# A change to a kernel

A Trainium2 kernel in Tile. Each change is traced through the code before it is run; then its result is given, and at the end why.

## The inputs

From the reference program:

~~~python
kernel_name = 'mk_macaron_d1_jaxref_r4_1d248c'
_drawn_inputs = setup_inputs
def setup_inputs(seed: int=0):
    np.random.seed(seed)
    _w = jnp.asarray
    def _L0_attn_setup():
        import jax, jax.numpy as jnp
        import numpy as np
        import math
        B, S, D = (4, 512, 256)
        H = 16
        HD = D // H
        DL = 64
        LAMBDA_DECAY = 0.01
        key = jax.random.key(seed)
        ks = jax.random.split(key, 8)
        sc = lambda fan_in: 1.0 / math.sqrt(fan_in)
        return {'x': jax.random.normal(ks[0], (B, S, D), dtype=jnp.float32), 'W_q': jax.random.normal(ks[1], (D, D), dtype=jnp.float32) * sc(D), 'W_k': jax.random.normal(ks[2], (D, D), dtype=jnp.float32) * sc(D), 'W_v': jax.random.normal(ks[3], (D, D), dtype=jnp.float32) * sc(D), 'W_o': jax.random.normal(ks[4], (D, D), dtype=jnp.float32) * sc(D), 'W_down_kv': jax.random.normal(ks[5], (D, DL), dtype=jnp.float32) * sc(D), 'W_up_k': jax.random.normal(ks[6], (DL, D), dtype=jnp.float32) * sc(DL), 'W_up_v': jax.random.normal(ks[7], (DL, D), dtype=jnp.float32) * sc(DL)}
    _L0_attn_in = _L0_attn_setup()
    def _L0_ffn_setup():
        import jax, jax.numpy as jnp
        import numpy as np
        EMBED = 256
        NUM_EXPERTS = 8
        TOP_K = 2
        key = jax.random.key(seed)
        ks = jax.random.split(key, 6)
        scale = EMBED ** (-0.5)
        return {'x': jax.random.normal(ks[0], (4, 1024, EMBED), jnp.float32), 'router_w': jax.random.normal(ks[1], (EMBED, NUM_EXPERTS), jnp.float32) * scale, 'router_b': jnp.zeros((NUM_EXPERTS,), jnp.float32), 'we_gate': jax.random.normal(ks[2], (NUM_EXPERTS, EMBED, EMBED), jnp.float32) * scale, 'we_up': jax.random.normal(ks[3], (NUM_EXPERTS, EMBED, EMBED), jnp.float32) * scale, 'we_down': jax.random.normal(ks[4], (NUM_EXPERTS, EMBED, EMBED), jnp.float32) * scale}
    _L0_ffn_in = _L0_ffn_setup()
    _d = {'L0_attn_x': _L0_attn_in['x'], 'L0_attn_W_q': _L0_attn_in['W_q'], 'L0_attn_W_k': _L0_attn_in['W_k'], 'L0_attn_W_v': _L0_attn_in['W_v'], 'L0_attn_W_o': _L0_attn_in['W_o'], 'L0_attn_W_down_kv': _L0_attn_in['W_down_kv'], 'L0_attn_W_up_k': _L0_attn_in['W_up_k'], 'L0_attn_W_up_v': _L0_attn_in['W_up_v'], 'L0_ffn_router_w': _L0_ffn_in['router_w'], 'L0_ffn_router_b': _L0_ffn_in['router_b'], 'L0_ffn_we_gate': _L0_ffn_in['we_gate'], 'L0_ffn_we_up': _L0_ffn_in['we_up'], 'L0_ffn_we_down': _L0_ffn_in['we_down']}
    _x0 = _d['L0_attn_x']
    _d['L0_attn_x'] = jax.random.normal(jax.random.fold_in(jax.random.key(seed), 1), (16, 1024, 256), dtype=_x0.dtype)
    del _x0
    return _d
def setup_inputs(seed=0):
    import zlib
    import numpy as np
    out = dict(_drawn_inputs(seed))
    spreads = {'L0_ffn_router_b': (0.0, 0.1)}
    factors = {}
    for name, (base, spread) in spreads.items():
        noise = np.random.default_rng([zlib.crc32(name.encode()), seed]).standard_normal(out[name].shape)
        drawn = base * np.exp(spread * noise) if base else spread * noise
        out[name] = jnp.asarray(drawn.astype(out[name].dtype))
    for name, factor in factors.items():
        out[name] = (out[name] * factor).astype(out[name].dtype)
    return out
~~~

## The kernel

This version passes the check below. Parts that the changes do not touch are left out, as marked.

~~~python
from collections import deque
from contextlib import ExitStack
import numpy as np
import concourse.bass as bass
import concourse.tile as tile
from concourse import mybir
from concourse.bass import IndirectOffsetOnAxis, ds
F32 = mybir.dt.float32
F32R = mybir.dt.float32r
I32 = mybir.dt.int32
AF = mybir.ActivationFunctionType
ALU = mybir.AluOpType
AX = mybir.AxisListType
PSUM = bass.MemoryType.PSUM
DRAM = bass.MemoryType.DRAM
PE = mybir.EngineType.PE
P = 128
D = 256
E = 8
S = 1024
H = 16
HD = 16
LAM = 0.01
EPS = 1e-5
VW = HD + 1
def constants():
    k = np.arange(P)
    nt = ntiles(max(CHUNKS))
    ti = np.broadcast_to(np.arange(nt, dtype=np.float32)[None, :, None], (1, nt, E)).reshape(1, nt * E)
    i = np.arange(S, dtype=np.float64) - S // 2
    tab = np.stack([np.exp(LAM * i), np.exp(-LAM * i)])
    dd = np.exp(-2 * LAM * np.maximum(k[:, None] - k[None, :], 0))
    c = np.arange(2 * S - P)
    return {
        "c_ident": np.eye(P, dtype=np.float32),
        "c_tri": (k[:, None] < k[None, :]).astype(np.float32),
        "c_ti": np.ascontiguousarray(ti),
        "c_decay": tab.astype(np.float32),
        "c_diag": dd.astype(np.float32),
        "c_toep": (np.exp(-LAM * np.abs(k[:, None] - (c[None, :] - (S - P)))) / 16).astype(np.float32),
        "c_blk": (k[:, None] // HD == k[None, :] // HD).astype(np.float32),
    }
class InOrder:
    def __init__(self, tc, eng):
        self.tc, self.eng = tc, eng
    def __getattr__(self, nm):
        f = getattr(self.eng, nm)
        def g(*a, **k):
            r = f(*a, **k)
            self.tc.keep_in_program_order(r)
            return r
        return g
def ntiles(ct):
    return (2 * ct) // P + E - 1
class Moe:
    def __init__(self, tc, ctx, ins, chunks, tag, xs, ys):
        self.tc, self.nc, self.ins, self.chunks, self.tag = tc, tc.nc, ins, chunks, tag
        self.xs, self.ys = xs, ys
        self.info = {}
        nc = tc.nc
        self.pe, self.ve, self.ac, self.gp = (InOrder(tc, e) for e in (nc.tensor, nc.vector, nc.scalar, nc.gpsimd))
        mk = lambda n, b, **k: ctx.enter_context(tc.tile_pool(name=n + tag, bufs=b, **k))
        self.cp = mk("cp", 1)
        self.px = mk("px", 5)
        self.pn = mk("pn", 9)
        self.pr = mk("pr", 2)
        self.p3 = mk("p3", 3)
        self.p4 = mk("p4", 4)
        self.pc = mk("pc", 2)
        self.ps_t = mk("ps_t", 3, space=PSUM)
        self.ps_g = mk("ps_g", 2, space=PSUM)
        self.ps_y = mk("ps_y", 1, space=PSUM)
        self.ps_r = mk("ps_r", 2, space=PSUM)
        cp = self.cp
        t = tag
        self.ident = cp.tile([P, P], F32, name="ident" + t)
        nc.sync.dma_start(self.ident, ins["c_ident"])
        self.tri = cp.tile([P, P], F32, name="tri" + t)
        nc.sync.dma_start(self.tri, ins["c_tri"])
        self.ones = cp.tile([P, P], F32, name="ones" + t)
        nc.vector.memset(self.ones, 1.0)
        self.rw = cp.tile([P, 2, E], F32, name="rw" + t)
        nc.sync.dma_start(self.rw, ins["L0_ffn_router_w"].rearrange("(k p) e -> p k e", p=P))
        self.rb = cp.tile([P, E], F32, name="rb" + t)
        nc.sync.dma_start(self.rb, ins["L0_ffn_router_b"].unsqueeze(0).to_broadcast([P, E]))
        nt = ins["c_ti"].shape[1] // E
        self.ti = cp.tile([1, nt, E], F32, name="ti" + t)
        nc.sync.dma_start(self.ti.rearrange("p n e -> p (n e)"), ins["c_ti"])
        self.desc = cp.tile([P, E], F32, name="desc" + t)
        for e in range(E):
            nc.vector.memset(self.desc[:, e : e + 1], float(E - e))
        self.mhalf = cp.tile([P, 4], F32, name="mhalf" + t)
        nc.vector.memset(self.mhalf, -0.5)
        self.W1 = cp.tile([P, E, 2, 2, 512], F32R, name="W1" + t)
        self.W2 = cp.tile([P, E, 2, 2, D], F32R, name="W2" + t)
    def load_weights(self):
        nc = self.nc
        ins = self.ins
        W1f = self.W1.rearrange("p e h k n -> p (e h k n)")
        W2f = self.W2.rearrange("p e h k n -> p (e h k n)")
        self.W1f, self.W2f = W1f, W2f
        for e in range(E):
            wa = self.pn.tile([P, 4, D], F32, name="xn" + self.tag)
            for j, nm in enumerate(("L0_ffn_we_gate", "L0_ffn_we_up")):
                nc.scalar.dma_start(
                    wa.rearrange("p (k j) n -> p k j n", j=2)[:, :, j, :], ins[nm][e].rearrange("(k p) n -> p k n", p=P)
                )
            wb = self.pn.tile([P, 4, D], F32, name="xn" + self.tag)
            nc.scalar.dma_start(wb[:, 0:2], ins["L0_ffn_we_down"][e].rearrange("(k p) n -> p k n", p=P))
            for src, dst in (
                (wa.rearrange("p (k j) n -> p k (j n)", j=2), self.W1[:, e]),
                (wb[:, 0:2], self.W2[:, e]),
            ):
                self.ac.activation(dst[:, 0], src, AF.Copy)
                self.ve.tensor_tensor(dst[:, 1], src, dst[:, 0].bitcast(F32), ALU.subtract)
            yield
    def n_route(self, c):
        return self.chunks[c][1] // 256 + 8
    def routed(self, c, xin):
        yield from self.route(c, xin)
        yield from self.slots(c)
    def n_routed(self, c):
        return self.n_route(c) + 14
    def n_scatter(self, c):
        return self.chunks[c][1] // 128
    def n_combine(self, c):
        return self.chunks[c][1] // 128 + 5
    def route(self, c, xin):
        nc = self.nc
        c0, ct = self.chunks[c]
        G = ct // P
        t = self.tag
        MG = max(n for _, n in self.chunks) // P
        lg = self.pr.tile([P, MG, E], F32, name="lg" + t)[:, :G]
        xts, xns, mvs, rss, xTs = {}, [], {}, {}, {}
        def load(u):
            r0 = c0 + (u // 2) * 512
            xts[u] = self.px.tile([P, 2, D], F32, name="xt" + t)
            nc.sync.dma_start(xts[u], xin[r0 : r0 + 512, :].rearrange("(p a) d -> p a d", a=4)[:, (u % 2) * 2 : (u % 2) * 2 + 2])
        def stats(u):
            st = self.p3.tile([P, 2, 6], F32, name="st" + t)
            mv = self.p4.tile([P, 2, 2], F32, name="mv" + t)
            for a in range(2):
                self.ve.bn_stats(st[:, a], xts[u][:, a])
                self.ve.bn_aggr(mv[:, a], st[:, a])
            ve = self.p4.tile([P, 2], F32, name="ve" + t)
            self.ve.tensor_scalar(ve, mv[:, :, 1], EPS, None, ALU.add)
            rs = self.p4.tile([P, 2], F32, name="rs" + t)
            self.gp.tensor_tensor(rs, ve, self.mhalf[:, :2], ALU.pow)
            mvs[u], rss[u] = mv, rs
        def norm(u):
            if u % 2 == 0:
                xns.append(self.pn.tile([P, 4, D], F32, name="xn" + t))
            mv, rs = mvs.pop(u), rss.pop(u)
            for a in range(2):
                self.ve.tensor_scalar(
                    xns[-1][:, (u % 2) * 2 + a], xts[u][:, a], mv[:, a, 0:1], rs[:, a : a + 1], ALU.subtract, ALU.mult
                )
        def trans(u):
            tp = self.ps_t.tile([P, 4, P], F32, name="tp" + t)
            for a in range(2):
                for k in range(2):
                    self.pe.transpose(tp[:, a * 2 + k], xns[u // 2][:, (u % 2) * 2 + a, k * P : k * P + P], self.ident)
            xTs[u] = self.p3.tile([P, 4, P], F32, name="xT" + t, bufs=3)
            self.ac.activation(xTs[u], tp, AF.Copy)
        def logits(u):
            xT = xTs.pop(u)
            lp = self.ps_r.tile([P, 2, E], F32, name="lp" + t, tag="rr" + t)
            for a in range(2):
                for k in range(2):
                    self.pe.matmul(lp[:, a], xT[:, a * 2 + k], self.rw[:, k], start=(k == 0), stop=(k == 1), skip_group_check=True)
            self.ve.tensor_tensor(lg[:, u * 2 : u * 2 + 2], lp, self.rb.unsqueeze(1).to_broadcast([P, 2, E]), ALU.add)
        self.info[c] = (lg, xns)
        yield from pipe(ct // 256, [(load, 0), (stats, 2), (norm, 4), (trans, 5), (logits, 7)])
    def slots(self, c):
        nc, tc = self.nc, self.tc
        ct = self.chunks[c][1]
        G = ct // P
        NT = ntiles(ct)
        t = self.tag
        pr = self.pr
        MG = max(n for _, n in self.chunks) // P
        MNT = ntiles(max(n for _, n in self.chunks))
        lg, xns = self.info[c]
        V = self.ve
        f3 = lambda nm, tag=None: pr.tile([P, MG, E], F32, name=nm + t, tag=(tag or nm) + t, bufs=1)[:, :G]
        f2 = lambda nm, dt=F32, b=1: pr.tile([P, MG], dt, name=nm + t, bufs=b)[:, :G]
        f1 = lambda nm, dt=F32: pr.tile([P, E], dt, name=nm + t, bufs=1)
# ... lines 189 to 193 left out
        for j in range(2):
# ... lines 195 to 202 left out
            V.tensor_tensor(o, eq, bc(fm), ALU.is_equal)
            oh.append(o)
            ms.append(m)
            if j == 0:
                l2 = f3("l2")
                V.scalar_tensor_tensor(l2, o, -3.0e38, lg, ALU.mult, ALU.add)
                src = l2
            yield
        dm = f2("dm")
        V.tensor_tensor(dm, ms[1], ms[0], ALU.subtract)
        ex = f2("ex")
        self.ac.activation(ex, dm, AF.Exp)
        den = f2("den")
        V.tensor_scalar(den, ex, 1.0, 2.0, ALU.add, ALU.mult)
        w1 = f2("w1", F32, 4)
        w2 = f2("w2", F32, 4)
        V.reciprocal(w1, den)
        V.tensor_tensor(w2, w1, ex, ALU.mult)
        ohs = f3("ohs")
        V.tensor_tensor(ohs, oh[0], oh[1], ALU.add)
        yield
        pre = self.ps_r.tile([P, MG, E], F32, name="pre" + t, tag="rr" + t)[:, :G]
        self.pe.matmul(pre, self.tri, ohs, start=True, stop=True)
        cnt = self.ps_r.tile([P, MG, E], F32, name="cnt" + t, tag="rr" + t)[:, :G]
# ... lines 227 to 233 left out
        while s < G:
            a, b = sc[cur], sc[1 - cur]
            V.tensor_copy(b[:, :s], a[:, :s])
            V.tensor_tensor(b[:, s:], a[:, s:], a[:, : G - s], ALU.add)
            cur = 1 - cur
            s *= 2
            yield
        inc = sc[cur]
        pos = f3("pos")
        V.tensor_tensor(pos, inc, cs, ALU.subtract)
        V.tensor_tensor(pos, pos, pre, ALU.add)
        ni = f1("ni", I32)
        V.tensor_scalar(ni, inc[:, G - 1], float(P - 1), None, ALU.add)
        ni2 = f1("ni2", I32)
        V.tensor_single_scalar(ni2, ni, 7, ALU.arith_shift_right)
# ... lines 249 to 251 left out
        for j, s in enumerate((1, 2, 4)):
            a, b = ca[j], ca[j + 1]
            V.tensor_copy(b[:, :s], a[:, :s])
            V.tensor_tensor(b[:, s:], a[:, s:], a[:, : E - s], ALU.add)
        end = ca[3]
        base = f1("base")
        V.tensor_tensor(base, end, tl, ALU.subtract)
        V.tensor_scalar(base, base, float(P), None, ALU.mult)
        V.tensor_tensor(pos, pos, bg(base), ALU.add)
        yield
        sl = []
        for j in range(2):
            pj = f3("pj", "eq")
            V.tensor_tensor(pj, oh[j], pos, ALU.mult)
            sf = f2("sf")
            V.tensor_reduce(sf, pj, AX.X, ALU.add)
            si = f2(f"slot{j}", I32, 4)
            V.tensor_copy(si, sf)
            sl.append(si)
            yield
        cmp = pr.tile([1, MNT, E], F32, name="cmp" + t, bufs=1)[:, :NT]
        V.tensor_tensor(cmp, self.ti[:, :NT], end[0:1].unsqueeze(1).to_broadcast([1, NT, E]), ALU.is_ge)
        ef = pr.tile([1, MNT], F32, name="ef" + t, bufs=1)[:, :NT]
        V.tensor_reduce(ef, cmp, AX.X, ALU.add)
        ei = pr.tile([1, MNT, 2], I32, name="ei" + t, bufs=3)[:, :NT]
        V.tensor_scalar(ei[:, :, 0], ef, float(E - 1), 2048.0, ALU.min, ALU.mult)
        V.tensor_scalar(ei[:, :, 1], ef, float(E - 1), 1024.0, ALU.min, ALU.mult)
        yield
        self.info[c] = (sl, w1, w2, ei, xns)
    def scatter(self, c):
        nc, tc = self.nc, self.tc
        ct = self.chunks[c][1]
        sl, xns = self.info[c][0], self.info[c][4]
        xs = self.xs[c % 2]
        grp = f"sc{self.tag}{c}"
        first = True
        for g in range(ct // 512):
            for a in range(4):
                for j in range(2):
                    col = g * 4 + a
                    r = nc.gpsimd.indirect_dma_start(
                        out=xs[0 : ntiles(ct) * P, :],
                        out_offset=IndirectOffsetOnAxis(ap=sl[j][:, col : col + 1], axis=0),
                        in_=xns[g][:, a, :],
                        in_offset=None,
                    )
                    if not first:
                        tc.declare_no_dep(r.ins, group=grp, reason="slots are distinct")
                    tc.add_to_no_dep_group(grp, r.ins)
                    first = False
                yield
    def experts(self, c):
        nc = self.nc
        t = self.tag
        _, ct = self.chunks[c]
        NT = ntiles(ct)
        ei = self.info[c][3]
# ... lines 309 to 311 left out
        def load(i):
            n = min(2, NT - i)
            x = self.p3.tile([P, 2, D], F32, name="xe" + t, bufs=2)
            nc.sync.dma_start(x[:, :n], xs[i * P : (i + n) * P, :].rearrange("(a p) d -> p a d", p=P))
            for j in range(n):
                xl[i + j] = x[:, j]
        def split(src, nm):
            hi = self.p3.tile([P, 2, P], F32R, name=nm + "h" + t, bufs=2)
            lo = self.p3.tile([P, 2, P], F32R, name=nm + "l" + t, bufs=2)
            self.ac.activation(hi, src, AF.Copy)
            self.ve.tensor_tensor(lo, src, hi.bitcast(F32), ALU.subtract)
            return hi, lo
        def tpx(i):
            tp = self.ps_t.tile([P, 4, P], F32, name="tp" + t)[:, :2]
            x = xl.pop(i)
            for k in range(2):
                self.pe.transpose(tp[:, k], x[:, k * P : k * P + P], self.ident)
            st[i] = [split(tp, "x")]
        def mm(ps, hl, wf, off, n):
            hi, lo = hl
            seq = [(hi, 0, 0), (hi, 0, 1), (hi, 1, 0), (hi, 1, 1), (lo, 0, 0), (lo, 0, 1)]
            for q, (s, w, k) in enumerate(seq):
                self.pe.matmul(
                    ps, s[:, k], wf[:, ds(off + (w * 2 + k) * n, n)], start=(q == 0), stop=(q == 5)
                )
        def gu(i):
            o1 = regs[i, 0]
            ps = self.ps_g.tile([P, 512], F32, name="gu" + t)
            mm(ps, st[i][0], self.W1f, o1, 512)
            sg = self.p3.tile([P, D], F32, name="sg" + t)
            self.ac.activation(sg, ps[:, :D], AF.Silu)
            self.ve.tensor_tensor(sg, ps[:, D:], sg, ALU.mult)
            st[i].append(sg)
        def tph(i):
            tp = self.ps_t.tile([P, 4, P], F32, name="tp" + t)[:, :2]
            for k in range(2):
                self.pe.transpose(tp[:, k], st[i][1][:, k * P : k * P + P], self.ident)
            st[i].append(split(tp, "h"))
        def dn(i):
            o2 = regs[i, 1]
            ps = self.ps_y.tile([P, D], F32, name="yp" + t)
            mm(ps, st[i][2], self.W2f, o2, D)
            y = self.p3.tile([P, D], F32, name="y" + t)
            self.ac.activation(y, ps, AF.Copy)
            nc.sync.dma_start(ys[i * P : (i + 1) * P, :], y)
            del st[i]
# ... lines 358 to 360 left out
        def rl(i):
            for j in range(2):
                regs[i, j] = nc.values_load(
                    ei[0:1, i, j : j + 1], engines=[PE], min_val=0, max_val=7 * (2048, 1024)[j],
                    skip_runtime_bounds_check_because="the expert number is clamped on chip")
        for i in range(-1, NT + 2):
            if i % 2 == 1 and i + 3 < NT:
# ... lines 368 to 375 left out
            if 0 <= i - 2 < NT:
                dn(i - 2)
            yield
    def combine(self, c, xin, xout):
        nc = self.nc
        t = self.tag
        c0, ct = self.chunks[c]
        sl, w1, w2 = self.info[c][:3]
        ys = self.ys[c % 2]
        xts, yts = {}, {}
        def gather(n):
            if n % 2 == 0:
                r0 = c0 + (n // 4) * 512
                xts[n // 2] = self.pc.tile([P, 2, D], F32, name="xc" + t, bufs=4)
                nc.sync.dma_start(xts[n // 2], xin[r0 : r0 + 512, :].rearrange("(p a) d -> p a d", a=4)[:, n % 4 : n % 4 + 2])
            for j in range(2):
                yts[n, j] = self.pc.tile([P, D], F32, name=f"yt{j}" + t, bufs=6)
                self.gp.indirect_dma_start(
                    out=yts[n, j][:, :], out_offset=None, in_=ys[0 : ntiles(ct) * P, :],
                    in_offset=IndirectOffsetOnAxis(ap=sl[j][:, n : n + 1], axis=0),
                )
        def add(n):
            xt = xts[n // 2]
            for j, w in enumerate((w1, w2)):
                self.ve.scalar_tensor_tensor(xt[:, n % 2], yts.pop((n, j)), w[:, n : n + 1], xt[:, n % 2], ALU.mult, ALU.add)
            if n % 2 == 1:
                r0 = c0 + (n // 4) * 512
                o = xout[r0 : r0 + 512, :].rearrange("(p a) d -> p a d", a=4)
                nc.sync.dma_start(o[:, n % 4 - 1 : n % 4 + 1], xt)
        yield from pipe(ct // P, [(gather, 0), (add, 5)])
def pipe(n, stages):
    for i in range(n + stages[-1][1]):
        for f, lag in reversed(stages):
            if 0 <= i - lag < n:
                f(i - lag)
        yield
def drain(gen):
    for _ in gen:
        pass
def weave(main, n, others):
    done = [0] * len(others)
    for i, _ in enumerate(main):
        f = (i + 1) / n
        for k, (g, m, a, b) in enumerate(others):
            while done[k] < m * min(1.0, (f - a) / (b - a)):
                done[k] += 1
                next(g, None)
    for g, *_ in others:
        drain(g)
def chain(*gens):
    for g in gens:
        yield from g
def moe(tc, ins, xin, xout, chunks, tag, xs, ys, fresh):
    nc = tc.nc
    with ExitStack() as ctx:
        m = Moe(tc, ctx, ins, chunks, tag, xs, ys)
        n = len(chunks)
        def prefill(k, r0, r1):
            for r in range(r0, r1, 512):
                e = min(512, r1 - r) // P
                nc.sync.dma_start(xs[k][r : r + e * P, :].rearrange("(a p) d -> p a d", p=P), z[:, :e])
        rows = [ntiles(x) * P for _, x in chunks]
        r0 = m.route(0, xin)
        next(r0)
        if fresh:
            z = m.pn.tile([P, 4, D], F32, name="xn" + tag)
            nc.vector.memset(z, 0.0)
            prefill(0, 0, rows[0])
        weave(r0, m.n_route(0), [(m.load_weights(), 8, 0.0, 1.0)])
        drain(m.slots(0))
        weave(m.scatter(0), m.n_scatter(0), [(m.routed(1, xin), m.n_routed(1), 0.0, 1.0)])
        if fresh:
            prefill(1, 0, max(rows[1::2]))
            prefill(0, rows[0], max(rows[0::2]))
        for c in range(n):
            others = []
            if c + 1 < n:
                others.append((m.scatter(c + 1), m.n_scatter(c + 1), 0.0, 0.93))
            if c > 0:
                others.append((m.combine(c - 1, xin, xout), m.n_combine(c - 1), 0.0, 0.93))
            if c + 2 < n:
                others.append((m.routed(c + 2, xin), m.n_routed(c + 2), 0.05, 0.95))
            weave(m.experts(c), ntiles(chunks[c][1]) + 3, others)
        drain(m.combine(n - 1, xin, xout))
class Attn:
    def __init__(self, tc, ctx, ins, nb, xin, xout, tag="B"):
        self.tc, self.nc, self.ins, self.nb, self.xin, self.xout = tc, tc.nc, ins, nb, xin, xout
        nc = tc.nc
        self.pe = InOrder(tc, nc.tensor)
        mk = lambda n, b, **k: ctx.enter_context(tc.tile_pool(name=n + tag, bufs=b, **k))
        self.cp = cp = mk("cp", 1)
        self.t1 = mk("t1", 1)
        self.t2 = mk("t2", 2)
        self.pp = mk("pp", 6)
        self.dp = mk("dp", 2, space=DRAM)
        self.ps_s = mk("ps_s", 3, space=PSUM)
        self.ps_o = mk("ps_o", 1, space=PSUM)
        self.ps_m = mk("ps_m", 1, space=PSUM)
        L = lambda n: ins["L0_attn_" + n]
        self.ident = cp.tile([P, P], F32, name="identB")
        nc.sync.dma_start(self.ident, ins["c_ident"])
        self.diag = cp.tile([P, P], F32, name="diagB")
        nc.sync.dma_start(self.diag, ins["c_diag"])
        self.mhalf = cp.tile([P, 2], F32, name="mhalfB")
        nc.vector.memset(self.mhalf, -0.5)
        self.tab = cp.tile([P, 2, S], F32, name="tabB")
        for v in range(2):
            nc.sync.dma_start(self.tab[:, v], ins["c_decay"][1 - v : 2 - v, :].to_broadcast([P, S]))
        def split(dst_h, dst_l, src):
            nc.scalar.activation(dst_h, src, AF.Copy)
            nc.vector.tensor_tensor(dst_l, src, dst_h.bitcast(F32), ALU.subtract)
        def wload(nm, src_ap, shape, scale=None):
            st = self.t1.tile(shape, F32, name="wst", tag="ah")
            nc.sync.dma_start(st, src_ap)
            if scale is not None:
                nc.scalar.mul(st, st, scale)
            hi = cp.tile(shape, F32R, name=nm + "h")
            lo = cp.tile(shape, F32R, name=nm + "l")
            split(hi, lo, st)
            return hi, lo
        r = lambda ap: ap.rearrange("(k p) n -> p k n", p=P)
        self.wq = wload("wq", r(L("W_q")), [P, 2, D], 1.0 / 16)
        self.wo = wload("wo", r(L("W_o")), [P, 2, D])
        self.up = []
        for nm in ("W_up_k", "W_up_v"):
            st = self.t1.tile([P, 2, D], F32, name="wst", tag="ah")[:, 0]
            nc.sync.dma_start(st[0:64], L(nm))
            nc.sync.dma_start(st[64:128], L(nm))
            hi = cp.tile([P, D], F32R, name=nm + "h")
            lo = cp.tile([P, D], F32R, name=nm + "l")
            split(hi, lo, st)
            self.up.append((hi, lo))
        wk = self.t1.tile([P, 2, D], F32, name="wst", tag="ah")
        wv = self.t1.tile([P, 2, D], F32, name="wst2", tag="al")
        nc.sync.dma_start(wk, r(L("W_k")))
        nc.sync.dma_start(wv, r(L("W_v")))
        nc.vector.tensor_tensor(wk, wk, wv, ALU.add)
        wkT = self.t1.tile([P, 2, D], F32, name="wst2", tag="al")
        for m in range(2):
            tp = self.ps_m.tile([P, 512], F32, name="m")
# ... lines 516 to 518 left out
        wd = self.t1.tile([P, 2, 2, 64], F32, name="wd", tag="ah")
        for j in range(2):
            nc.sync.dma_start(wd[:, :, j, :], r(L("W_down_kv")))
        hi = cp.tile([P, 2, P], F32R, name="wlh")
        lo = cp.tile([P, 2, P], F32R, name="wll")
        self.wl = (hi, lo)
        for d in range(2):
            tp = self.ps_m.tile([P, 512], F32, name="m")
# ... lines 527 to 529 left out
        self.V = [cp.tile([P, 8, H, VW], F32, name=f"V{i}") for i in range(2)]
        for v in self.V:
            nc.gpsimd.memset(v[:, :, :, HD : HD + 1], 1.0)
        self.Q = [[cp.tile([P, 2, S], F32R, name=f"Q{i}{a}") for a in range(2)] for i in range(2)]
        self.K = [[cp.tile([P, 2, S], F32R, name=f"K{i}{a}") for a in range(4)] for i in range(2)]
# ... lines 535 to 537 left out
        self.O = self.ps_o.tile([P, 512], F32, name="O")
# ... lines 539 to 541 left out
    def prep(self, b):
        nc, ins = self.nc, self.ins
        dq = self.dp.tile([2, H, HD, 2, S], F32, name="dq")
        dk = self.dp.tile([H, 2, HD, 2, S], F32, name="dk")
        self.st[b] = (dq, dk)
        V = self.V[b % 2]
        mm = self.pe.matmul
        for hf in range(2):
            xT = {}
            xh = self.t1.tile([P, 2, 512], F32R, name="xTh")
            xl = self.t1.tile([P, 2, 512], F32R, name="xTl")
            xs = []
            for t2 in range(2):
                T = hf * 4 + t2 * 2
                x = self.t2.tile([P, 2, D], F32, name="xb")
                r0 = b * S + T * P
                nc.sync.dma_start(x, self.xin[r0 : r0 + 256, :].rearrange("(a p) d -> p a d", p=P))
                stt = self.t2.tile([P, 2, 6], F32, name="stt")
                mv = self.t2.tile([P, 2, 2], F32, name="mv")
# ... lines 561 to 563 left out
                rs = self.t2.tile([P, 2], F32, name="rs")
                nc.vector.tensor_scalar(rs, mv[:, :, 1], EPS, None, ALU.add)
                rs2 = self.t2.tile([P, 2], F32, name="rs2")
                nc.gpsimd.tensor_tensor(rs2, rs, self.mhalf, ALU.pow)
                xs.append((x, mv, rs2))
                yield
            for t2 in range(2):
                x, mv, rs2 = xs[t2]
                for a in range(2):
                    nc.vector.tensor_scalar(x[:, a], x[:, a], mv[:, a, 0:1], rs2[:, a : a + 1], ALU.subtract, ALU.mult)
                tp = self.ps_m.tile([P, 512], F32, name="m").rearrange("p (k a c) -> p k a c", k=2, a=2)
# ... lines 575 to 580 left out
                nc.vector.tensor_tensor(xl[:, :, c], tv, xh[:, :, c].bitcast(F32), ALU.subtract)
                yield
            cols = slice(hf * 512, hf * 512 + 512)
            def rows(ps, dst, m):
                ys = []
                for v in range(2):
                    y = self.t2.tile([P, 512], F32, name="yq")
                    nc.vector.tensor_tensor(y, ps, self.tab[:, v if dst is dq else 1 - v, cols], ALU.mult)
                    ys.append(y)
                for v in range(2):
                    z = self.t2.tile([P, 2, 512], F32R, name="yz")
                    nc.vector.tensor_copy(z[:, 0], ys[v])
                    (nc.gpsimd if v else nc.vector).tensor_tensor(z[:, 1], ys[v], z[:, 0].bitcast(F32), ALU.subtract)
                    if dst is dq:
                        nc.sync.dma_start(
                            dq[:, m * 8 : m * 8 + 8, :, v, cols].rearrange("l h c s -> (h c) l s"), z.bitcast(F32)
# ... lines 597 to 600 left out
            for m in range(2):
                ps = self.ps_m.tile([P, 512], F32, name="m")
# ... lines 603 to 607 left out
                rows(ps, dq, m)
                yield
                yield
            ps = self.ps_m.tile([P, 512], F32, name="m")
            wh, wl = self.wl
# ... lines 613 to 615 left out
            lat = self.t1.tile([P, 512], F32R, name="lat")
            nc.vector.tensor_copy(lat, ps)
            nc.vector.tensor_tensor(lat[64:128], ps[64:128], lat[64:128].bitcast(F32), ALU.subtract)
            yield
            for m in range(2):
                ps = self.ps_m.tile([P, 512], F32, name="m")
                for i in range(2):
                    mm(ps, self.up[0][i][:, m * P : m * P + P], lat, start=(i == 0), stop=(i == 1))
                rows(ps, dk, m)
                yield
                yield
            for t2 in range(2):
                ps = self.ps_m.tile([P, 512], F32, name="m")
# ... lines 629 to 632 left out
                T = hf * 4 + t2 * 2
                nc.vector.tensor_copy(V[:, T : T + 2, :, 0:HD], ps.rearrange("p (a h c) -> p a h c", a=2, h=H))
                yield
    def load(self, b, g):
        nc = self.nc
# ... lines 638 to 650 left out
    def s_unit(self, b, g, hf, T):
# ... lines 652 to 656 left out
        for a in range(2):
            sp = self.ps_s.tile([P, 2, 512], F32, name="s")
# ... lines 659 to 667 left out
            pt = self.pp.tile([P, 2, 512], F32, name="p")
# ... lines 669 to 671 left out
    def av_unit(self, b, g, hf, T, pts):
        nc = self.nc
        V = self.V[b % 2]
        for j in range(4):
            self.pe.matmul(
                self.O[32 * j : 32 * j + VW, :], V[:, T, g * 4 + j, :], pts[j // 2][:, j % 2, :],
                start=(T == 0), stop=(T == 7), skip_group_check=True, tile_position=(0, 32 * j),
            )
    def norm(self, b, g, hf):
        nc = self.nc
        osb = self.t2.tile([P, 512], F32, name="osb")
        nc.vector.tensor_copy(osb, self.O)
        if b not in self.att:
            self.att[b] = self.t1.tile([P, 8, D], F32, name="att")
        att = self.att[b]
        def piece():
            tp = self.ps_m.tile([P, 512], F32, name="m")
            for q in range(4):
                self.pe.transpose(tp[:, q * P : q * P + P], osb[:, q * P : q * P + P], self.ident)
            tv = tp.rearrange("p (q h c) -> p q h c", q=4, h=4)
            rc = self.t2.tile([P, 4, 4], F32, name="rc")
            nc.vector.reciprocal(rc, tv[:, :, :, HD])
            nc.vector.tensor_tensor(
                att[:, hf * 4 : hf * 4 + 4, g * 64 : g * 64 + 64].rearrange("p q (h c) -> p q h c", h=4),
                tv[:, :, :, 0:HD], rc.unsqueeze(3).to_broadcast([P, 4, 4, HD]), ALU.mult,
            )
        return piece
    def finish(self, b):
# ... lines 700 to 702 left out
        for t2 in range(4):
            T = t2 * 2
            tp = self.ps_m.tile([P, 512], F32, name="m")
# ... lines 706 to 708 left out
            ah = self.t1.tile([P, 512], F32R, name="ah", tag="ah")
            al = self.t1.tile([P, 512], F32R, name="al", tag="al")
            nc.vector.tensor_copy(ah, tp)
            nc.vector.tensor_tensor(al, tp, ah.bitcast(F32), ALU.subtract)
            xr = self.t2.tile([P, 2, D], F32, name="xr")
# ... lines 714 to 716 left out
            ps = self.ps_m.tile([P, 512], F32, name="m")
# ... lines 718 to 725 left out
    LAG = 2
    def run(self):
# ... lines 728 to 747 left out
        def av(now):
            b, g, hf, T, pts = pend.popleft()
            self.av_unit(b, g, hf, T, pts)
            if T == 7:
                jobs.append((now + 2, self.norm(b, g, hf)))
                if g == 3 and hf == 1:
                    jobs.append((now + 2, self.finish(b)))
# ... lines 755 to 772 left out
        while step(n + 10):
            pass
def attention(tc, ins, xin, xout, nb):
    with ExitStack() as ctx:
        Attn(tc, ctx, ins, nb, xin, xout).run()
def score_guard(tc, ins, pool):
    nc = tc.nc
    with ExitStack() as c:
        sp = c.enter_context(tc.tile_pool(name="gs", bufs=1))
        pp = c.enter_context(tc.tile_pool(name="gps", bufs=2, space=PSUM))
        L = lambda n: ins["L0_attn_" + n]
        r = lambda ap: ap.rearrange("(k p) n -> p k n", p=P)
        ident = sp.tile([P, P], F32, name="g_id")
        blk = sp.tile([P, P], F32, name="g_blk")
        ones = sp.tile([P, P], F32, name="g_ones")
# ... lines 788 to 791 left out
        for n in ("W_q", "W_k", "W_v"):
            w[n] = sp.tile([P, 2, D], F32, name="g_" + n)
            nc.sync.dma_start(w[n], r(L(n)))
        wd = sp.tile([P, 2, 64], F32, name="g_wd")
        nc.sync.dma_start(wd, r(L("W_down_kv")))
        up = sp.tile([64, 2, D], F32, name="g_up")
# ... lines 798 to 801 left out
        wT = sp.tile([P, 2, D], F32, name="g_wT")
        for m in range(2):
            tp = pp.tile([P, 512], F32, name="gp")
# ... lines 805 to 807 left out
        tp = pp.tile([P, 512], F32, name="gp")
        for m in range(2):
            nc.tensor.matmul(tp[:64, :D], wd[:, m], wT[:, m], start=(m == 0), stop=(m == 1))
        latT = sp.tile([64, D], F32, name="g_latT")
        nc.vector.tensor_copy(latT, tp[:64, :D])
        M = sp.tile([P, 2, 2, D], F32, name="g_M")
        for k in range(2):
            tp = pp.tile([P, 512], F32, name="gp")
            nc.tensor.matmul(tp, latT[:, k * P : k * P + P], up.rearrange("p j n -> p (j n)"), start=True, stop=True)
            nc.vector.tensor_copy(M[:, k].rearrange("p j n -> p (j n)"), tp)
        st = sp.tile([P, 3], F32, name="g_st")
        G = [sp.tile([P, P], F32, name=f"g_G{i}") for i in range(2)]
        for m in range(2):
            ms = slice(m * P, m * P + P)
            for i, a in enumerate((w["W_q"], M[:, :, 0])):
                tp = pp.tile([P, 512], F32, name="gp")
# ... lines 824 to 826 left out
            r1 = sp.tile([P, P], F32, name="g_r1")
            r2 = sp.tile([P, P], F32, name="g_r2")
            for dst, (a, b) in ((r1, (0, 1)), (r2, (1, 0))):
                tp = pp.tile([P, 512], F32, name="gp")
                nc.tensor.matmul(tp[:, :P], G[a], G[b], start=True, stop=True)
                nc.vector.tensor_copy(dst, tp[:, :P])
            nc.vector.tensor_tensor(r1, r1, r2, ALU.mult)
            rs = sp.tile([P, 2], F32, name="g_rs")
            nc.vector.memset(rs, 0.0)
            nc.vector.tensor_reduce(rs[:, 0:1], r1, AX.X, ALU.add)
            tp = pp.tile([P, 512], F32, name="gp")
            nc.tensor.matmul(tp[:, :2], blk, rs, start=True, stop=True)
            nc.vector.tensor_scalar(st[:, m : m + 1], tp[:, 0:1], 250.0, None, ALU.is_le)
        sq = sp.tile([P, 2, D], F32, name="g_sq")
        nc.vector.tensor_tensor(sq, M[:, :, 1], M[:, :, 1], ALU.mult)
        rs = sp.tile([P, 2], F32, name="g_rs")
        nc.vector.memset(rs, 0.0)
        nc.vector.tensor_reduce(rs[:, 0:1], sq.rearrange("p k n -> p (k n)"), AX.X, ALU.add)
        tp = pp.tile([P, 512], F32, name="gp")
        nc.tensor.matmul(tp[:, :2], ones, rs, start=True, stop=True)
        nc.vector.tensor_scalar(st[:, 2:3], tp[:, 0:1], 1.0e10, None, ALU.is_le)
        tp = pp.tile([P, 512], F32, name="gp")
        nc.tensor.matmul(tp[:, :3], ones, st, start=True, stop=True)
        tot = sp.tile([1, 1], F32, name="g_tot")
        nc.vector.tensor_reduce(tot, tp[0:1, :3], AX.X, ALU.add)
        flag = pool.tile([1, 1], I32, name="g_flag")
        nc.vector.tensor_scalar(flag, tot, 3.0 * P - 0.5, None, ALU.is_lt)
    return flag
def general_attention(tc, ins, xin, xout, nb):
    nc = tc.nc
    with ExitStack() as ctx:
        mk = lambda n, b, **k: ctx.enter_context(tc.tile_pool(name=n + "G", bufs=b, **k))
        cp = mk("cp", 1)
        t2 = mk("t2", 2)
        ps = mk("ps", 2, space=PSUM)
        pss = mk("pss", 2, space=PSUM)
        L = lambda n: ins["L0_attn_" + n]
        r = lambda ap: ap.rearrange("(k p) n -> p k n", p=P)
        def ld(nm, shape, src):
            t = cp.tile(shape, F32, name="G_" + nm)
            nc.sync.dma_start(t, src)
            return t
        ident = ld("id", [P, P], ins["c_ident"])
        toep = ld("toep", [P, 2 * S - P], ins["c_toep"])
# ... lines 871 to 874 left out
        mhalf = cp.tile([P, 8], F32, name="G_mh")
        nc.vector.memset(mhalf, -0.5)
        nc.vector.tensor_tensor(wk, wk, wv, ALU.add)
        wT = cp.tile([P, 2, D], F32, name="G_wT")
        for m in range(2):
            tp = ps.tile([P, 512], F32, name="gp")
# ... lines 881 to 883 left out
        wl = cp.tile([P, 2, 64], F32, name="G_wl")
        for d in range(2):
            tp = ps.tile([P, 512], F32, name="gp")
# ... lines 887 to 889 left out
        with tc.For_i(0, nb * S, S) as row:
            x = cp.tile([P, 8, D], F32, name="G_x")
            nc.sync.dma_start(x, xin[ds(row, S), :].rearrange("(t p) d -> p t d", p=P))
            xn = cp.tile([P, 8, D], F32, name="G_xn")
            xnT = cp.tile([P, 2, S], F32, name="G_xnT")
            att = cp.tile([P, 8, D], F32, name="G_att")
            st = cp.tile([P, 8, 6], F32, name="G_st")
            mv = cp.tile([P, 8, 2], F32, name="G_mv")
            ve = cp.tile([P, 8], F32, name="G_ve")
            rs = cp.tile([P, 8], F32, name="G_rs")
            for t in range(8):
                nc.vector.bn_stats(st[:, t], x[:, t])
                nc.vector.bn_aggr(mv[:, t], st[:, t])
            nc.vector.tensor_scalar(ve, mv[:, :, 1], EPS, None, ALU.add)
            nc.gpsimd.tensor_tensor(rs, ve, mhalf, ALU.pow)
            for t in range(8):
                nc.vector.tensor_scalar(xn[:, t], x[:, t], mv[:, t, 0:1], rs[:, t : t + 1], ALU.subtract, ALU.mult)
                tp = ps.tile([P, 512], F32, name="gp")
                for k in range(2):
                    nc.tensor.transpose(tp[:, k * P : k * P + P], xn[:, t, k * P : k * P + P], ident)
                nc.vector.tensor_copy(xnT[:, :, t * P : t * P + P], tp[:, :D].rearrange("p (k c) -> p k c", k=2))
            lat = cp.tile([64, S], F32, name="G_lat")
            for hf in range(2):
                c = slice(hf * 512, hf * 512 + 512)
                tp = ps.tile([P, 512], F32, name="gp")
# ... lines 915 to 917 left out
            with tc.For_i(0, D, HD) as col:
                wq = t2.tile([P, 2, HD], F32, name="G_wq")
                nc.sync.dma_start(wq, r(L("W_q")[:, ds(col, HD)]))
                uk = t2.tile([64, HD], F32, name="G_uk")
                nc.sync.dma_start(uk, L("W_up_k")[:, ds(col, HD)])
                uv = t2.tile([64, HD], F32, name="G_uv")
                nc.sync.dma_start(uv, L("W_up_v")[:, ds(col, HD)])
                q = t2.tile([HD, S], F32, name="G_q")
                k_ = t2.tile([HD, S], F32, name="G_k")
                v = t2.tile([P, 8, HD], F32, name="G_v")
                o = t2.tile([P, 8, HD], F32, name="G_o")
                for hf in range(2):
                    c = slice(hf * 512, hf * 512 + 512)
                    tp = ps.tile([P, 512], F32, name="gp")
# ... lines 932 to 934 left out
                    tp = ps.tile([P, 512], F32, name="gp")
                    nc.tensor.matmul(tp[:HD], uk, lat[:, c], start=True, stop=True)
                    nc.vector.tensor_copy(k_[:, c], tp[:HD])
                for t in range(8):
                    tp = ps.tile([P, 512], F32, name="gp")
                    nc.tensor.matmul(tp[:, :HD], lat[:, t * P : t * P + P], uv, start=True, stop=True)
                    nc.vector.tensor_copy(v[:, t], tp[:, :HD])
                for t in range(8):
                    sc = t2.tile([P, S], F32, name="G_sc")
                    for hf in range(2):
                        c = slice(hf * 512, hf * 512 + 512)
                        tp = pss.tile([P, 512], F32, name="gs")
# ... lines 947 to 949 left out
                    mx = t2.tile([P, 1], F32, name="G_mx")
                    nc.vector.tensor_reduce(mx, sc, AX.X, ALU.max)
                    nc.vector.tensor_scalar(sc, sc, mx, None, ALU.subtract)
                    nc.scalar.activation(sc, sc, AF.Exp)
                    sm = t2.tile([P, 1], F32, name="G_sm")
                    nc.vector.tensor_reduce(sm, sc, AX.X, ALU.add)
                    rc = t2.tile([P, 1], F32, name="G_rc")
                    nc.vector.reciprocal(rc, sm)
                    pt = t2.tile([P, 8, P], F32, name="G_pt")
                    for j in range(2):
                        tp = pss.tile([P, 512], F32, name="gs")
# ... lines 961 to 963 left out
                    op = ps.tile([P, 512], F32, name="gp")
                    for j in range(8):
                        nc.tensor.matmul(op[:, :HD], pt[:, j], v[:, j], start=(j == 0), stop=(j == 7))
                    nc.vector.tensor_scalar(o[:, t], op[:, :HD], rc, None, ALU.mult)
                nc.vector.tensor_copy(att[:, :, ds(col, HD)], o)
            for t in range(8):
                tp = ps.tile([P, 512], F32, name="gp")
                for k in range(2):
                    nc.tensor.transpose(tp[:, k * P : k * P + P], att[:, t, k * P : k * P + P], ident)
                aT = t2.tile([P, 2, P], F32, name="G_aT")
                nc.vector.tensor_copy(aT.rearrange("p k c -> p (k c)"), tp[:, :D])
                tp = ps.tile([P, 512], F32, name="gp")
                for k in range(2):
                    nc.tensor.matmul(tp[:, :D], aT[:, k], wo[:, k], start=(k == 0), stop=(k == 1))
                nc.vector.tensor_tensor(x[:, t], tp[:, :D], x[:, t], ALU.add)
            nc.sync.dma_start(xout[ds(row, S), :].rearrange("(t p) d -> p t d", p=P), x)
CHUNKS = (1024, 2048, 4096, 4096, 3072, 2048)
def spans(sizes):
    out, o = [], 0
    for n in sizes:
        out.append((o, n))
        o += n
    return out
def build(tc, ins, out):
    nc = tc.nc
    nt, nb = out.shape[0], out.shape[0] // S
    with ExitStack() as ctx:
        dp = ctx.enter_context(tc.tile_pool(name="xd", bufs=1, space=DRAM))
        fp = ctx.enter_context(tc.tile_pool(name="fl", bufs=1))
        x1 = dp.tile([nt, D], F32, name="x1")
        x2 = dp.tile([nt, D], F32, name="x2")
        flag = score_guard(tc, ins, fp)
        R = max(ntiles(c) for c in CHUNKS) * P
        xs = [dp.tile([R, D], F32, name=f"xs{i}") for i in range(2)]
        ys = [dp.tile([R, D], F32, name=f"ys{i}") for i in range(2)]
        moe(tc, ins, ins["L0_attn_x"], x1, spans(CHUNKS), "A", xs, ys, True)
        attention(tc, ins, x1, x2, nb)
        rv = nc.values_load(
            flag[0:1, 0:1], min_val=0, max_val=1, skip_runtime_bounds_check_because="it is the result of a comparison"
        )
        with tc.If(rv != 0):
            general_attention(tc, ins, x1, x2, nb)
        moe(tc, ins, x2, out, spans(CHUNKS), "C", xs, ys, False)
_INS = [
    "L0_attn_x", "L0_attn_W_q", "L0_attn_W_k", "L0_attn_W_v", "L0_attn_W_o", "L0_attn_W_down_kv", "L0_attn_W_up_k",
    "L0_attn_W_up_v", "L0_ffn_router_w", "L0_ffn_router_b", "L0_ffn_we_gate", "L0_ffn_we_up", "L0_ffn_we_down",
]
def kernel(**inputs):
    import concourse.bacc as bacc
    from concourse.bass_utils import run_bass_kernel_spmd
    x = np.ascontiguousarray(inputs["L0_attn_x"])
    arrays = {n: np.ascontiguousarray(inputs[n]) for n in _INS}
# ... lines 1016 to 1018 left out
    ins = {
        n: nc.dram_tensor("in_" + n, a.shape, mybir.dt.from_np(a.dtype), kind="ExternalInput").ap()
        for n, a in arrays.items()
    }
    out = nc.dram_tensor("out_x", arrays["L0_attn_x"].shape, F32, kind="ExternalOutput").ap()
    with tile.TileContext(nc) as tc:
        build(tc, ins, out)
    r = run_bass_kernel_spmd(nc, [{"in_" + n: a for n, a in arrays.items()}], core_ids=[0])
    return r.results[0]["out_x"].reshape(x.shape)
~~~

## The check

Each version is built for the chip and then run in the instruction-level simulator with its race detector on. The run must end, and the outputs must be finite and agree with the reference within bounds. A version can fail by a data race, a semaphore race, a deadlock, NaN or inf, wrong values, a read of memory that it has not written, or a refusal by the build. The simulator fills memory that was never written with NaN and refuses most reads of bytes that still belong to an earlier tile. Tile gives a tile its slot at its first write; tiles of one tag take their slots in the order in which the code first writes them, while other ready work may be reordered; a deadlock over slots is found when the kernel is built. The race detector takes semaphore waits and drains, with what follows from them, as order. Queue order serves between TensorE's matmuls and transposes, except in the row-tile case below; on another engine it does not order a compute instruction's write after an earlier compute instruction's read, whatever the distance. It also counts as data races, when nothing orders them, two engines on one PSUM bank and 32-partition quadrant, reads included; two matmuls from different row tiles of one tiling mode into one bank and quadrant; and two Pool instructions in which different Q7 cores both read or both write the same 16 partitions, the cores being counted from each operand's start partition. A wait on an engine's compute instruction covers its earlier compute instructions. Most reads of SBUF or PSUM bytes last written under another tensor's name are refused, padding included.

## Change 1, to the kernel above

~~~diff
--- before.py
+++ after.py
@@ -14,6 +14,7 @@
 PSUM = bass.MemoryType.PSUM
 DRAM = bass.MemoryType.DRAM
 PE = mybir.EngineType.PE
+NO_SYNC = mybir.DependencyInfo(mybir.DependencyClass.NoSync, mybir.DependencyReason.DATA)
 P = 128
 D = 256
 E = 8
@@ -42,12 +43,13 @@
     }
 class InOrder:
     def __init__(self, tc, eng):
-        self.tc, self.eng = tc, eng
+        self.tc, self.eng, self.last = tc, eng, None
     def __getattr__(self, nm):
         f = getattr(self.eng, nm)
         def g(*a, **k):
             r = f(*a, **k)
             self.tc.keep_in_program_order(r)
+            self.last = r.ins
             return r
         return g
 def ntiles(ct):
@@ -295,6 +297,8 @@
                         in_=xns[g][:, a, :],
                         in_offset=None,
                     )
+                    if self.gp.last is not None:
+                        tc.add_manual_dep(r.ins, self.gp.last.name, NO_SYNC, reason="program order")
                     if not first:
                         tc.declare_no_dep(r.ins, group=grp, reason="slots are distinct")
                     tc.add_to_no_dep_group(grp, r.ins)
~~~

### Trace

1. The hunks in order.
- Hunk 1 defines `NO_SYNC`, a `DependencyInfo(NoSync, DATA)` constant. It touches no buffer.
- Hunk 2 gives `InOrder` a field `last`, set to `r.ins` after every wrapped call, on `pe`, `ve`, `ac`, `gp`.
- Hunk 3 adds `tc.add_manual_dep(r.ins, self.gp.last.name, NO_SYNC, ...)` to each indirect scatter DMA in `scatter`. It touches the GpSimd queue order, the tags `xn` (9 slots), `rs` (4), `xt` (5), `yt0`/`yt1` (6), and `xs`.

2. Does `r.ins` exist for wrapped calls? `scatter` already reads `r.ins` from `indirect_dma_start`, and `keep_in_program_order(r)` takes the same `r`, so a builder returns an instruction handle. The printed wrapped calls are matmul, transpose, activation, vector ops, `pow` and gather. Left-out lines of `slots` and `experts` may hold more wrapped calls and are not guessed at.

3. What is `self.gp.last`? `last` is an instance attribute, so `__getattr__` is bypassed. The printed `self.gp` calls are the `pow` in `stats` and the gather in `combine`. The scatter uses `nc.gpsimd`, so `last` is never a scatter. At `scatter(0)`, `route(0)` has been drained: 1024/256 = 4 units, and `last` is the `pow` of u=3. Each `Moe` builds its own `gp`, so no name crosses from pass A to pass C.

4. Direction of the edge. The call form is `add_manual_dep(from_inst, to_inst.name, ...)`. The sibling `issue_after(ins)` adds an edge "to `ins` from each instruction the block traces", and those instructions queue behind `ins`. So the from side is the dependent one: the scatter issues after `last`. That points backward in trace order, like the data edges.

5. Suspicion under the opposite reading: would `pow` u=3 have to follow the scatter? The scatter reads `sl[j]`, which comes from `slots`, `lg`, `logits`, `xns`, `norm` and `rs`, which that `pow` writes. That would be a cycle at the first scatter. Step 4's wording puts the edge the other way, and the cycle does not form.

6. Can the new edges close a cycle over slots? A cycle needs `last` to wait for a slot whose release needs a later-traced scatter. Scatters release `xn`. Count `xn` in trace order, in tiles of 512 rows: chunks hold 2, 4, 8, 8, 6, 4.
- `scatter(0)` with `routed(1)`: 2 + 4 + `z` = 7, within 9.
- c=0: `scatter(1)` (4 tiles) with `routed(2)` (8 tiles). NT = 23, so 26 trips. `n_routed(2)` = 16+8+14 = 38. `pipe` runs `norm(u)` at step u+4, so tile k is first written at `next` number 2k+5.
- With `z` released after the prefills, tile k=5 is the tenth and needs scatter group 0 done. `next` 15 comes at f ≥ 0.05+0.9·14/38 ≈ 0.38, when 16·0.38/0.93 ≈ 6.5, so 7 yields are traced and group 0 (4 yields) is complete.
- k=7 needs 3 groups: `next` 19 at f ≈ 0.48, exact trip f = 13/26 = 0.5, giving 16·0.5/0.93 = 8.6, so 9 yields. Only 2 groups are traced. That needs a closer look.

7. Recount of step 6. `load_weights` also takes 16 `xn` tiles, all released early, and chunk 0's two tiles are free after `scatter(0)`. Live at k=7 are chunk 1's unscattered tiles plus 8. With 2 groups done that is 2 + 8 = 10 > 9, so `norm(14)` waits for group 2, whose scatters are traced partly later. Those scatters now follow `last`.
- At that trip `stats(16)` does not exist, since units run 0..15. `stats(15)` ran at step 17 (`next` 18), before `norm(14)` at step 18.
- `pow(15)` needs `self.ve` work traced before `norm(14)`, `xt` of `load(15)` and an `rs` slot freed by `norm(11)`. None of these waits for group 2, so the edge points to an instruction that can run.

8. The tight case, c=1: `scatter(2)` has 32 yields, `routed(3)` 8 tiles, NT = 71, 74 trips. One slot is spare, so tile k needs k groups.
- k=1: `next` 7, f ≈ 0.19, 32·0.19/0.93 ≈ 6.6 yields, at least 4.
- k=4: `next` 13, f ≈ 0.334, 11.5 yields, against 16 needed. `norm(8)` must wait for group 3, yields 13 to 16.

9. Follow it. At `next` 14, f > 0.358, `pipe` traces `stats(11)`, whose `self.ve` ops sit in program order after `norm(8)`, and `pow(11)` becomes `last`. Yield 16 comes at f > 15·0.93/32 = 0.436, later. The cycle would be: scatter → `pow(11)` → `norm(8)` → `xn` slot → that scatter.

10. A count disagrees with a constant: `ntiles(4096)` = 8192//128 + 7 = 71 stands, and the fractions do not depend on it. Check the bufs: `mk("pn", 9)`, tile k makes 8 + k + 1 − groups ≤ 9, so groups ≥ k. That stands. Even where `last` is a gather traced after `pow(11)`, `keep_in_program_order` chains it behind that `pow`. Before the change the scatters floated free of that chain and released the slot, which is why `nc.gpsimd` was used.

11. Step 7 at c=0: yields 10 to 12 of group 2 follow `pow(15)` at most, with no combine yet, so that case closes and c=1 is the first cycle.

12. Races: NoSync edges remove no wait, and `declare_no_dep` is unchanged.

13. Forecast. Group 3 of `scatter(2)` queues behind a `pow` that needs `norm(8)`, which needs the `xn` slot only that group frees. This holds on every schedule, and the build should report a deadlock over slots. The reversed edge reading of step 5 would give a cycle too.

Verdict before the run: it deadlocks (chance of passing: 6 in 100).

### Result

The version deadlocked.

~~~text
DeadlockException: Deadlock detected!
Tile xcA_4921 (needed by I-4922, InstDMACopy from kernel.py::394) is waiting for a slot of tag 'xcA' (without tag= or offset=, a tile's tag is its name) of pool 'pcA' (bufs=4); all of that tag's slots are held by xcA_2502, xcA_2791, xcA_3225, xcA_3689.
Tile yt0A_3691 (needed by I-3694, InstDMACopy from kernel.py::50) is waiting for a slot of tag 'yt0A' (without tag= or offset=, a tile's tag is its name) of pool 'pcA' (bufs=6); all of that tag's slots are held by yt0A_2504, yt0A_2621, yt0A_2793, yt0A_2999, yt0A_3227, yt0A_3460.
Tile yt1A_3695 (needed by I-3698, InstDMACopy from kernel.py::50) is waiting for a slot of tag 'yt1A' (without tag= or offset=, a tile's tag is its name) of pool 'pcA' (bufs=6); all of that tag's slots are held by yt1A_2508, yt1A_2625, yt1A_2797, yt1A_3003, yt1A_3231, yt1A_3464.
Tile xtA_3334 (needed by I-3335, InstDMACopy from kernel.py::141) is waiting for a slot of tag 'xtA' (without tag= or offset=, a tile's tag is its name) of pool 'pxA' (bufs=5); all of that tag's slots are held by xtA_2951, xtA_3032, xtA_3108, xtA_3175, xtA_3261.
Tile xnA_3248 (needed by I-3249, InstTensorScalarPtr from kernel.py::50) is waiting for a slot of tag 'xnA' (without tag= or offset=, a tile's tag is its name) of pool 'pnA' (bufs=9); all of that tag's slots are held by xnA_1290, xnA_1391, xnA_1488, xnA_1589, xnA_1732, xnA_1831, xnA_2801, xnA_2938, xnA_3095.
Tile xeA_3495 (needed by I-3496, InstDMACopy from kernel.py::319) is waiting for a slot of tag 'xeA' (without tag= or offset=, a tile's tag is its name) of pool 'p3A' (bufs=2); all of that tag's slots are held by xeA_3177, xeA_3336.
If the tiles on a line above must be live at the same time, raise bufs= for their tag or give some of them another tag.
  line 1028, in kernel: with tile.TileContext(nc) as tc:
~~~

## Trying a fix

Steps 8 and 9 found this cycle, one tile late: `xnA_3248` is k=3, behind `xnA_2801`, `xnA_2938`, `xnA_3095` and six chunk-2 tiles. `next` 11 falls in trip 22, yield 12 in trip 24. The repair must trace each scatter group before its slot is needed; pacing costs no SBUF.

~~~diff
--- before.py
+++ after.py
@@ -455,5 +455,5 @@
             others = []
             if c + 1 < n:
-                others.append((m.scatter(c + 1), m.n_scatter(c + 1), 0.0, 0.93))
+                others.append((m.scatter(c + 1), m.n_scatter(c + 1), 0.0, 0.5))
             if c > 0:
                 others.append((m.combine(c - 1, xin, xout), m.n_combine(c - 1), 0.0, 0.93))
~~~

At c=1, tile k needs 4k yields by f = 0.145 + 0.0474k; the tightest, k=7, needs 28 and has at least 31. At c=0, k=7 needs 12 and has 16; c=2 and c=3 have more room. Every `xn` release is then traced before its reuse, so the edges point backward. The remaining risk is a fault in left-out lines or in the new interleaving of scatters and gathers that the deadlock hid. Chance of passing: 85 in 100.

The patched version passed the check.

The run confirms that pacing the scatters cures the deadlock in the check; the patched version was not run on a chip. All three hunks of the change stay; given up is the scatters' spread to f = 0.93. "trip 22, yield 12 in trip 24" is false: `experts(1)` has 42 trips, so 13 and 14. "must" is too strong: an edge to a `self.gp` instruction older than the waiting `norm` would also do.

## Why change 1 failed

A slot may be freed only by instructions that do not depend on its next writer. The rule comes from the code: `scatter` frees `xn` slots, and the added edge ties it to `self.gp.last`, which can depend on that writer. The Trainium skill (PSUM — Partial Sum Buffer) states that the VectorE and GpSimd queues are strict FIFO. At build time the link is `keep_in_program_order`: it holds the `self.ve` calls of `stats(8)`, whose result `pow(8)` reads, behind `norm(6)`. Before the change the scatters carried no such edge and could move ahead.

On a chip. The build stops while the instructions are being ordered, so no program exists and nothing reaches a chip.

The trace in hindsight. The trace's cause was right, its instance one group late. Steps 8 and 9 decided it.
- Step 8, "NT = 71, 74 trips": `experts(1)` runs the 2048 chunk, so NT = 39 and 42 trips.
- Step 8, k=4 "11.5 yields": at trip 15 of 42, 13 are traced.
- Step 13, "Group 3 ... `norm(8)`": step 8 skipped k=3, which has 11 of its 12 yields, so the build stops at group 2, `pow(8)` and `norm(6)`.

Step 4 inferred the edge direction from wording. The stall among `combine` tiles, not at the first scatter, supports it and step 11. The pass with every edge kept supports it again.

Step 10's "which is why `nc.gpsimd` was used" was a guess. Its "the fractions do not depend on it" holds of the thresholds but not of the counts: f moves in whole trips, so k=4 has 13 yields with 42 trips and 12 with 74.

To carry over. When an ordering edge ties a slot-releasing instruction to the last instruction traced on its queue, count for every tile of that tag, in turn, whether the releasing instructions are traced before the slot's next writer. Where they are not, as at c=0 with k=7, a cycle closes only if the instruction that they follow depends on that writer.
